# A change to a kernel

A Trainium2 kernel in raw Bass. Each change is traced through the code before it is run; then its result is given, and at the end why.

## The inputs

From the reference program:

~~~python
kernel_name = 'mk_adj_ffn_d1_adj_r2_e8e964'
~~~

The reference program's inputs, by name, type and shape:

~~~text
x: float32 [32, 256, 128]
adj: float32 [32, 256, 256]
nodemask: float32 [32, 256]
L0_gnn_W: float32 [128, 128]
L0_gnn_b: float32 [128]
L0_gnn_a1: float32 [128]
L0_gnn_a2: float32 [128]
L0_gnn_att_b: float32 []
L0_ffn_gate_w: float32 [128, 16]
L0_ffn_gate_b: float32 [16]
L0_ffn_w1: float32 [16, 128, 256]
L0_ffn_b1: float32 [16, 256]
L0_ffn_w2: float32 [16, 256, 128]
L0_ffn_b2: float32 [16, 128]
L0_ffn_gamma: float32 [128]
L0_ffn_beta: float32 [128]
~~~

## The kernel

This version passes the check below. Parts that the changes do not touch are left out, as marked.

~~~python
from contextlib import ExitStack
import concourse.bass as bass
from concourse import mybir
F32 = mybir.dt.float32
BF16 = mybir.dt.bfloat16
I32 = mybir.dt.int32
U32 = mybir.dt.uint32
ALU = mybir.AluOpType
ACT = mybir.ActivationFunctionType
AX = mybir.AxisListType.X
P = 128
D = 128
GRAPHS, NODES = 32, 256
TPG = NODES // P
PAIRS = GRAPHS // 2
TPP = 2 * TPG
TILES = GRAPHS * TPG
TOKENS = GRAPHS * NODES
XCHUNKS = ((0, 4), (4, 16), (16, 32), (32, 48), (48, 64))
TPX = max(hi - lo for lo, hi in XCHUNKS)
EXPERTS, HID, TOPK = 16, 256, 2
FC = HID // P
BT = 256
TPB = BT // P
IN_RING = 8
RING = 4
NBLK = -(-(TOKENS * TOPK // BT + EXPERTS) // IN_RING) * IN_RING
BTURNS = NBLK // IN_RING
CAP = TOKENS + BT
PAD_ROW = EXPERTS * CAP
TO, WEIGHT, FIRST = D, D + 1, D + 2
RW = D + 3
B1, B2 = HID + FC * D, HID + FC * D + FC
WCOLS = B2 + D
HA = D + 2
GT = 4
GROUPS = TILES // GT
CRING = 4
CTURNS = GROUPS // CRING
DVE_FROM = 3
LOOP_FROM, LOOP_TO = 4, PAIRS - 2
SCATTERS = TPP * TOPK
EPS = 1e-5
def begun(turn, ago=1):
    return not isinstance(turn, int) or turn >= ago
def valid(pair):
    return not isinstance(pair, int) or 0 <= pair < PAIRS
def build(nc, x, adj, nodemask, gnn_w, gnn_b, gnn_a1, gnn_a2, att_b, gate_w, gate_b, experts, gamma, beta, out):
    ctx = ExitStack()
    with ctx:
        def sb(name, shape, dt=F32):
            return ctx.enter_context(nc.sbuf_tensor(name, shape, dt))
        def sem(name):
            return ctx.enter_context(nc.semaphore(name))
        sorted_x = nc.dram_tensor("sorted_x", (PAD_ROW + BT, RW), F32, kind="Internal").ap()
        token_y = nc.dram_tensor("token_y", (TOKENS * TOPK, D), F32, kind="Internal").ap()
        ident = sb("ident", [P, P])
        before = sb("before", [P, P], BF16)
# ... lines 59 to 62 left out
        iota_e = sb("iota_e", [P, EXPERTS])
# ... lines 64 to 75 left out
        gate_w_sb = sb("gate_w_sb", [D, EXPERTS])
        gate_b_bc = sb("gate_b_bc", [P, EXPERTS])
        gamma_bc = sb("gamma_bc", [P, D])
        beta_bc = sb("beta_bc", [P, D])
        mask_t = sb("mask_t", [P, TILES])
        mask_sq = sb("mask_sq", [P, TILES])
        xmid = sb("xmid", [P, TILES, D])
        mv1 = sb("mv1", [P, TILES, 2])
        rs1 = sb("rs1", [P, TILES])
# ... lines 85 to 93 left out
        den = sb("den", [P, 4, 2, TPG])
        st2 = sb("st2", [P, TPP, 6])
        mv2 = sb("mv2", [P, TPP, 2])
        rs2 = sb("rs2", [P, 4, TPP])
        lead = sb("lead", [P, TPP])
        xrow = sb("xrow", [P, 2, TOPK, TPP, RW])
        xn2 = sb("xn2", [P, TPP, D])
        xn2T = sb("xn2T", [P, TPP * P])
        logits = sb("logits", [P, TPP, EXPERTS])
        m8 = sb("m8", [P, TPP, 8])
        i8 = sb("i8", [P, TPP, 8], U32)
        onehot = sb("onehot", [P, TPP, TOPK, EXPERTS])
        chosen = sb("chosen", [P, TPP, EXPERTS], BF16)
        count = sb("count", [P, EXPERTS])
        row_of = sb("row_of", [P, TPP, EXPERTS])
        picked = sb("picked", [P, TPP, TOPK, EXPERTS])
        rows = sb("rows", [P, 2, TPP, TOPK], I32)
        cnt_i = sb("cnt_i", [P, 2, EXPERTS], I32)
        nblk = sb("nblk", [P, EXPERTS])
# ... lines 113 to 123 left out
        y_row = sb("y_row", [P, RING, TPB], I32)
        got = sb("got", [P, CRING, GT, TOPK, D])
        y = sb("y", [P, CRING, GT, D])
        st3 = sb("st3", [P, CRING, GT, 6])
# ... lines 128 to 131 left out
        psum = ctx.enter_context(nc.psum_tensor("psum", [P, 8, 512], F32))
# ... lines 133 to 135 left out
        h_v = h_ps[:, 0:TPG * HA].rearrange("p (t c) -> p t c", c=HA)
        gate_v = route_ps[:, 0:TPP * EXPERTS].rearrange("p (t e) -> p t e", e=EXPERTS)
        rank_v = route_ps[:, TPP * EXPERTS:2 * TPP * EXPERTS].rearrange("p (t e) -> p t e", e=EXPERTS)
        total_v = route_ps[:, 2 * TPP * EXPERTS:(2 * TPP + 1) * EXPERTS]
        weights_in, consts_in, late_in = sem("weights_in"), sem("consts_in"), sem("late_in")
        const_done = sem("const_done")
        pool_step, dve_step = sem("pool_step"), sem("dve_step")
# ... lines 143 to 147 left out
        adjT_g, h_g, s1_done, h_sb_g, sig_g, att_g = (
            sem("adjT_g"), sem("h_g"), sem("s1_done"), sem("h_sb_g"), sem("sig_g"), sem("att_g"))
        agg_g, xmid_done = sem("agg_g"), sem("xmid_done")
        stats2, rstd2_done, xn2_done, xrow_done = sem("stats2"), sem("rstd2_done"), sem("xn2_done"), sem("xrow_done")
        x_kept = sem("x_kept")
        x2T_done, x2T_copied, gate_done = sem("x2T_done"), sem("x2T_copied"), sem("gate_done")
        chosen_done, rank_done, rows_done = sem("chosen_done"), sem("rank_done"), sem("rows_done")
        scattered = [sem(f"scattered{p}") for p in range(2)]
        fill_done, table_cols, table_ps, table_done, filled = (
# ... lines 157 to 165 left out
        res_out = [sem(f"res_out{q}") for q in range(CRING)]
        pool_passed, dve_passed, sp_passed = sem("pool_passed"), sem("dve_passed"), sem("sp_passed")
        def free_after(i, slot):
            return 16 * SCATTERS * ((i - slot) // 2)
        x_v = x.rearrange("g (t p) c -> p (g t) c", p=P)
        out_v = out.rearrange("g (t p) c -> p (g t) c", p=P)
        adj_v = adj.rearrange("g (t p) n -> g p t n", p=P)
        token_v = token_y.rearrange("(t p k) c -> p t k c", p=P, k=TOPK)
        block = ctx.enter_context(nc.Block())
        @block.sync
        def _(sp):
# ... lines 177 to 183 left out
            def load_adj(i):
                for p in range(2):
                    if begun(i):
                        sp.wait_ge(adjT_g, 2 * i + p - 1)
                    sp.dma_start(adj_in[:, p, :, :], adj_v[2 * i + p, :, :, :]).then_inc(adj_in_s[p], 16)
            load_adj(0)
            for dst, src in ((gate_w_sb[:, :], gate_w), (gate_b_bc[:, :], gate_b.partition_broadcast(P)),
                             (gamma_bc[:, :], gamma.partition_broadcast(P)),
                             (beta_bc[:, :], beta.partition_broadcast(P))):
# ... lines 193 to 198 left out
            for e in range(0, EXPERTS, 2):
                row = sp.value_load(fill_row[0:1, e:e + 1], min_val=0, max_val=PAD_ROW - BT)
                sp.dma_start(sorted_x[bass.ds(row, BT), :].rearrange("(p t) c -> p t c", t=TPB),
                             pad_rows[:, :, :]).then_inc(filled, 16)
            sp.wait_ge(table_done, 1)
            def load_block(k, q):
                b = k * IN_RING + q
                entry = sp.value_load(tab[0:1, bass.ds(b, 1)], min_val=0, max_val=PAD_ROW * EXPERTS + EXPERTS - 1)
                e = (entry & (EXPERTS - 1)).with_bounds(min_val=0, max_val=EXPERTS - 1)
                row = (entry >> (EXPERTS.bit_length() - 1)).with_bounds(min_val=0, max_val=PAD_ROW)
                if begun(k):
                    sp.wait_ge(yb_done, b - IN_RING + 1)
                    sp.sem_inc(sp_passed, 1)
                sp.dma_start(wb[:, q, :], experts[bass.ds(e, 1), :, :].rearrange("a p c -> p (a c)")
                             ).then_inc(block_in[q], 16)
                if not begun(k) and q == 0:
                    sp.wait_ge(filled, 16 * (EXPERTS + 1))
                    sp.wait_ge(scattered[0], 16 * SCATTERS * PAIRS // 2)
                    sp.wait_ge(scattered[1], 16 * SCATTERS * PAIRS // 2)
                sp.dma_start(xb[:, q, :, :], sorted_x[bass.ds(row, BT), :].rearrange("(p t) c -> p t c", t=TPB)
                             ).then_inc(block_in[q], 16)
            for q in range(IN_RING):
# ... lines 221 to 226 left out
            def load_group(k, q):
                g = k * CRING + q
                if begun(k):
                    sp.wait_ge(added, g - CRING + 1)
                sp.dma_start(got[:, q, :, :, :], token_v[:, bass.ds(g * GT, GT), :, :]).then_inc(got_in[q], 16)
            for q in range(CRING):
                load_group(0, q)
            with sp.Fori(1, CTURNS) as k:
                for q in range(CRING):
                    load_group(k, q)
            for q in range(CRING):
                sp.wait_ge(res_out[q], 16 * CTURNS)
        @block.gpsimd
        def _(pool):
            g = nc.gpsimd
            g.memset(ident[:, :], 0.0).then_inc(pool_step, 1)
            g.memset(before[:, :], 1.0).then_inc(pool_step, 1)
            g.memset(pad_rows[:, :, :], 0.0).then_inc(pool_step, 1)
            g.memset(ones[:, :], 1.0).then_inc(const_done, 1)
            g.memset(ones_f[:, :], 1.0).then_inc(const_done, 1)
            g.memset(neg_half[:, :], -0.5).then_inc(const_done, 1)
            g.memset(eps_t[:, :], EPS).then_inc(const_done, 1)
            for k in range(TOPK):
                g.memset(xrow[:, :, k, :, FIRST], 1.0 - k).then_inc(const_done, 1)
            pool.wait_ge(pool_step, 3)
            g.affine_select(out=ident[:, :], in_=ident[:, :], compare_op=ALU.not_equal, fill=1.0, base=0,
                            pattern=[[-1, P]], channel_multiplier=1).then_inc(const_done, 1)
            g.affine_select(out=before[:, :], in_=before[:, :], compare_op=ALU.is_gt, fill=0.0, base=0,
                            pattern=[[1, P]], channel_multiplier=-1).then_inc(const_done, 1)
            for dst, pattern, base, by_partition in (
                    (iota_e[:, :], [[1, EXPERTS]], 0, 0), (iota_p[:, :], [[0, 1]], 0, 1),
                    (first_row[:, :], [[CAP, EXPERTS]], 0, 0), (result_row[:, :, :], [[1, TOPK], [2 * P, TILES]], 0, 2),
                    (pad_rows[:, :, TO], [[2, TPB]], 2 * TOKENS, 2 * TPB)):
                g.iota(dst, pattern=pattern, base=base, channel_multiplier=by_partition,
                       allow_small_or_imprecise_dtypes=True).then_inc(const_done, 1)
            def rstd1_of(c):
                lo, hi = XCHUNKS[c]
                pool.wait_ge(stats1, c + 1)
                g.tensor_scalar(rs1[:, lo:hi], mv1[:, lo:hi, 1], EPS, None, ALU.add).then_inc(pool_step, 1)
                g.tensor_scalar(shift1[:, 0, lo:hi], mv1[:, lo:hi, 0], -1.0, None, ALU.mult).then_inc(pool_step, 1)
                pool.wait_ge(pool_step, 3 + 3 * c + 2)
                g.tensor_tensor(rstd1[:, lo:hi], rs1[:, lo:hi], neg_half[:, 0:hi - lo], ALU.pow).then_inc(pool_step, 1)
                pool.wait_ge(pool_step, 3 + 3 * c + 3)
                g.tensor_tensor(shift1[:, 1, lo:hi], shift1[:, 0, lo:hi], rstd1[:, lo:hi], ALU.mult
                                ).then_inc(rstd1_done, (hi - lo) // TPP)
            def rstd2(i):
                pool.wait_ge(stats2, i + 1)
                g.tensor_tensor(rs2[:, 1, :], rs2[:, 0, :], neg_half[:, 0:TPP], ALU.pow).then_inc(pool_step, 1)
                pool.wait_ge(pool_step, 3 + 3 * len(XCHUNKS) + i + 1)
                g.tensor_tensor(rs2[:, 3, :], rs2[:, 2, :], rs2[:, 1, :], ALU.mult).then_inc(rstd2_done, 1)
            def scatter(slot, tiles):
                for t in tiles:
                    for k in range(TOPK):
                        pool.indirect_dma_start(
                            sorted_x, bass.IndirectOffsetOnAxis(ap=rows[:, slot, t, k:k + 1], axis=0),
                            xrow[:, slot, k, t, :], None).then_inc(scattered[slot], 16)
            def turn(m, slot):
                if valid(m - 3):
                    pool.wait_ge(xrow_done, m - 2)
                    pool.wait_ge(rows_done, m - 2)
                    pool.sem_inc(pool_passed, 1)
                    scatter(slot, range(TPP - 1))
                if valid(m - 1):
                    rstd2(m - 1)
                if valid(m - 3):
                    scatter(slot, range(TPP - 1, TPP))
            for c in range(len(XCHUNKS)):
                rstd1_of(c)
            for m in range(1, LOOP_FROM):
                turn(m, (m - 3) % 2)
            with pool.Fori(0, (LOOP_TO - LOOP_FROM) // 2) as j:
                for s in range(2):
                    turn(LOOP_FROM + 2 * j + s, (LOOP_FROM + s - 3) % 2)
            for m in range(LOOP_TO, PAIRS + 3):
                turn(m, (m - 3) % 2)
            with pool.Fori(0, NBLK // RING) as k:
                for q in range(RING):
                    pool.wait_ge(yb_done, k * RING + q + 1)
                    pool.sem_inc(pool_passed, 1)
                    for t in range(TPB):
                        pool.indirect_dma_start(
                            token_y, bass.IndirectOffsetOnAxis(ap=y_row[:, q, t:t + 1], axis=0), yb[:, q, t, :], None,
                            bounds_check=TOKENS * TOPK - 1, oob_is_err=False).then_inc(yb_out[q], 16)
            def finish(k, q):
                i = k * CRING + q
                pool.wait_ge(z_done, i + 1)
                g.tensor_tensor(z[:, q, :, :], z[:, q, :, :], gamma_bc[:, None, :].broadcast_to([P, GT, D]), ALU.mult
                                ).then_inc(scaled, 1)
                if begun(k):
                    pool.wait_ge(res_out[q], 16 * k)
                pool.wait_ge(scaled, i + 1)
                g.tensor_tensor(res[:, q, 0:DVE_FROM, :], z[:, q, 0:DVE_FROM, :], xmid[:, bass.ds(i * GT, DVE_FROM), :],
                                ALU.add).then_inc(res_done, 1)
            for q in range(CRING):
                finish(0, q)
            with pool.Fori(1, CTURNS) as k:
                for q in range(CRING):
                    finish(k, q)
        @block.scalar
        def _(act):
            for c, (lo, hi) in enumerate(XCHUNKS):
                if c == 1:
                    act.wait_ge(weights_in, 16 * 6)
                act.dma_start(xmid[:, lo:hi, :], x_v[:, lo:hi, :]).then_inc(x_in[c], 16)
            def norm1(i):
                act.wait_ge(rstd1_done, i + 1)
                if begun(i):
                    act.wait_ge(xT_done, i)
                for t in range(TPP):
                    tile = bass.ds(i * TPP + t, 1)
                    last = act.activation(xn[:, t, :], xmid[:, tile, :].rearrange("p a c -> p (a c)"), ACT.Identity,
                                          bias=shift1[:, 1, tile], scale=rstd1[:, tile])
                last.then_inc(xn_done, 1)
            def transposed2(i):
                act.wait_ge(x2T_done, i + 1)
                if begun(i):
                    act.wait_ge(gate_done, i)
                act.copy(xn2T[:, :], xT_ps).then_inc(x2T_copied, 1)
            def keep(i, slot):
                if begun(i, 2):
                    act.wait_ge(scattered[slot], free_after(i, slot))
                act.copy(xrow[:, slot, :, :, TO], result_row[:, :, bass.ds(i * TPP, TPP)])
                act.copy(xrow[:, slot, :, :, 0:D], xn2[:, None, :, :].broadcast_to([P, TOPK, TPP, D])).then_inc(x_kept, 1)
            def weigh(i, slot):
                act.wait_ge(chosen_done, i + 1)
                for k in range(TOPK):
                    last = act.activation(xrow[:, slot, k, :, WEIGHT], lead[:, :], ACT.Sigmoid, scale=1.0 - 2.0 * k)
                last.then_inc(xrow_done, 1)
            def transposed(i):
                act.wait_ge(xT_done, i + 1)
                if begun(i):
                    act.wait_ge(h_g, 2 * i)
                act.copy(xnT[:, :], xT_ps).then_inc(xT_copied, 1)
            def keep_h(i, p, slot):
                act.wait_ge(h_g, 2 * i + p + 1)
                if begun(i, 2):
                    act.wait_ge(agg_g, 2 * i + p - 3)
                act.copy(h_sb[:, slot, p, :, :], h_v).then_inc(h_sb_g, 1)
            def sigmoids(i, slot):
                act.wait_ge(s1_done, i + 1)
                for p in range(2):
                    act.wait_ge(h_sb_g, 2 * i + p + 1)
                    if begun(i):
                        act.wait_ge(att_g, 2 * i + p - 1)
                    for t in range(TPG):
                        last = act.activation(sig[:, p, t, :], s1_ps[:, p * NODES:(p + 1) * NODES], ACT.Sigmoid,
                                              bias=h_sb[:, slot, p, t, HA - 1:HA])
                    last.then_inc(sig_g, 1)
            def norm2(i):
                act.wait_ge(rstd2_done, i + 1)
                if begun(i):
                    act.wait_ge(x2T_done, i)
                    act.wait_ge(x_kept, i)
                for t in range(TPP):
                    last = act.activation(xn2[:, t, :], xmid[:, bass.ds(i * TPP + t, 1), :].rearrange("p a c -> p (a c)"),
                                          ACT.Identity, bias=rs2[:, 3, t:t + 1], scale=rs2[:, 1, t:t + 1])
                last.then_inc(xn2_done, 1)
            def turn(m, slot):
                if valid(m - 2):
                    transposed2(m - 2)
                if valid(m + 1):
                    keep_h(m + 1, 0, 1 - slot)
                if valid(m + 2):
                    norm1(m + 2)
                if valid(m + 1):
                    keep_h(m + 1, 1, 1 - slot)
                    sigmoids(m + 1, 1 - slot)
                if valid(m - 2):
                    keep(m - 2, slot)
                if valid(m + 2):
                    transposed(m + 2)
                if valid(m - 2):
                    weigh(m - 2, slot)
                if valid(m - 1):
                    norm2(m - 1)
            act.wait_ge(const_done, 13)
# ... lines 403 to 412 left out
            for e in range(1, EXPERTS, 2):
                row = act.value_load(fill_row[0:1, e:e + 1], min_val=0, max_val=PAD_ROW - BT)
                act.dma_start(sorted_x[bass.ds(row, BT), :].rearrange("(p t) c -> p t c", t=TPB),
                              pad_rows[:, :, :]).then_inc(filled, 16)
            def relu(k, q):
                b = k * IN_RING + q
                act.wait_ge(l1_done, b + 1)
                if begun(k) or q >= RING:
                    act.wait_ge(l2_done, b - RING + 1)
                for c in range(FC):
                    last = act.activation(hid[:, q % RING, c, :], psum[:, 2 + q % 2, c * BT:(c + 1) * BT], ACT.Relu,
                                          bias=wb[:, q, B1 + c:B1 + c + 1])
                last.then_inc(hid_done, 1)
                if begun(k) or q >= RING:
                    act.wait_ge(yb_done, b - RING + 1)
                for t in range(TPB):
# ... lines 429 to 436 left out
            def deviation(k, q):
                act.wait_ge(y_done, k * CRING + q + 1)
                act.activation(rs3[:, q, 0, :], mv3[:, q, :, 1], ACT.Sqrt, bias=eps_t[:, :]).then_inc(std_done, 1)
            def normalise(k, q):
                g = k * CRING + q
                act.wait_ge(shift_done, g + 1)
                if begun(k):
                    act.wait_ge(res_done, g - CRING + 1)
                    act.wait_ge(dve_added, g - CRING + 1)
                for t in range(GT):
                    last = act.activation(z[:, q, t, :], y[:, q, t, :], ACT.Identity, bias=rs3[:, q, 2, t:t + 1],
                                          scale=rs3[:, q, 1, t:t + 1])
                last.then_inc(z_done, 1)
            def store_group(k, q):
                g = k * CRING + q
                act.wait_ge(res_done, g + 1)
                act.wait_ge(dve_added, g + 1)
                act.dma_start(out_v[:, bass.ds(g * GT, GT), :], res[:, q, :, :]).then_inc(res_out[q], 16)
            for q in range(CRING):
                deviation(0, q)
                normalise(0, q)
            store_group(0, 0)
            with act.Fori(1, CTURNS) as k:
                for q in range(CRING):
                    deviation(k, q)
                    normalise(k, q)
                    if q < CRING - 1:
                        store_group(k - 1, q + 1)
                    else:
                        store_group(k, 0)
            for q in range(1, CRING):
                store_group(CTURNS - 1, q)
        @block.vector
        def _(dve):
            v = nc.vector
            steps = [0]
            def step(instruction):
                instruction.then_inc(dve_step, 1)
                steps[0] = steps[0] + 1
                return steps[0]
            def setup():
                dve.wait_ge(weights_in, 16 * 6)
                v.tensor_copy(a1_bc[:, :], vec[:, 0:1].broadcast_to([P, P])).then_inc(setup_dve, 1)
                v.tensor_tensor(vec[:, 3:4], vec[:, 0:1], vec[:, 1:2], ALU.add).then_inc(setup_dve, 1)
                v.memset(h_bias[:, D:D + 1], 1.0).then_inc(setup_dve, 1)
                v.memset(w_aug[:, D:D + 1], 0.0).then_inc(setup_dve, 1)
# ... lines 483 to 488 left out
                v.tensor_copy(u1_bc[:, :], psum[:, 0, 2 * P:3 * P]).then_inc(setup_dve, 1)
                v.tensor_tensor(h_bias[:, D + 1:D + 2], psum[0:1, 0, P + 1:P + 2], att_b_sb[:, :], ALU.add
                                ).then_inc(setup_dve, 1)
                dve.wait_ge(dve_step, n)
                step(v.tensor_tensor(mask_sq[:, :], mask_t[:, :], mask_t[:, :], ALU.mult))
            def stats_of(c):
                lo, hi = XCHUNKS[c]
                dve.wait_ge(x_in[c], 16)
                if c:
                    dve.wait_ge(stats1, c)
                for t in range(lo, hi):
                    n = step(v.bn_stats(st1[:, t - lo, :], xmid[:, t, :]))
                dve.wait_ge(dve_step, n)
                for t in range(lo, hi):
                    last = v.bn_aggr(mv1[:, t, :], st1[:, t - lo, :])
                last.then_inc(stats1, 1)
            def attend(i, p, t):
                if t == 0:
                    dve.wait_ge(adjT_g, 2 * i + p + 1)
                    dve.wait_ge(sig_g, 2 * i + p + 1)
                    if begun(i):
                        dve.wait_ge(agg_g, 2 * i + p - 1)
                last = v.scalar_tensor_tensor(
                    out=att[:, p, t, :], in0=adjT_ps[:, p, t * NODES:(t + 1) * NODES],
                    scalar=mask_t[:, bass.ds((2 * i + p) * TPG + t, 1)], in1=sig[:, p, t, :], op0=ALU.mult, op1=ALU.mult)
                if t == TPG - 1:
                    last.then_inc(att_g, 1)
            def by_graph(cols, i):
                return cols[:, bass.ds(i * TPP, TPP)].rearrange("p (g t) -> p g t", t=TPG)
            def attention_and_residual(m):
                i, res, now = m - 1, valid(m - 1), valid(m)
                if res:
                    dve.wait_ge(agg_g, 2 * i + 2)
                    n = step(v.tensor_tensor(den[:, 0, :, :], agg_v[:, :, :, D], by_graph(mask_t, i), ALU.mult))
                if now:
                    attend(m, 0, 0)
                if res:
                    dve.wait_ge(dve_step, n)
                    n = step(v.tensor_scalar(den[:, 1, :, :], den[:, 0, :, :], 1e-8, None, ALU.add))
                if now:
                    attend(m, 0, 1)
                if res:
                    dve.wait_ge(dve_step, n)
                    n = step(v.reciprocal(den[:, 2, :, :], den[:, 1, :, :]))
                if now:
                    attend(m, 1, 0)
                if res:
                    dve.wait_ge(dve_step, n)
                    n = step(v.tensor_tensor(den[:, 3, :, :], den[:, 2, :, :], by_graph(mask_sq, i), ALU.mult))
                if now:
                    attend(m, 1, 1)
                if res:
                    dve.wait_ge(dve_step, n)
                    for t in range(TPP):
                        row = xmid[:, bass.ds(i * TPP + t, 1), :].rearrange("p a c -> p (a c)")
                        ins = v.scalar_tensor_tensor(out=row, in0=agg_v[:, t // TPG, t % TPG, 0:D],
                                                     scalar=den[:, 3, t // TPG, t % TPG:t % TPG + 1],
                                                     in1=row, op0=ALU.mult, op1=ALU.add)
                    ins.then_inc(xmid_done, 1)
            def variance_and_route(m):
                i, var, now = m - 1, valid(m - 1), valid(m - 2)
                if var:
                    dve.wait_ge(xmid_done, i + 1)
                    dve.sem_inc(dve_passed, 1)
                    for t in range(TPP):
                        n = step(v.bn_stats(st2[:, t, :], xmid[:, bass.ds(i * TPP + t, 1), :].rearrange("p a c -> p (a c)")))
                if now:
                    dve.wait_ge(gate_done, m - 1)
                    n = step(v.tensor_tensor(logits[:, :, :], gate_v, gate_b_bc[:, None, :].broadcast_to([P, TPP, EXPERTS]),
                                             ALU.add))
                if now:
                    dve.wait_ge(dve_step, n)
                    dve.sem_inc(dve_passed, 1)
                    for t in range(TPP):
                        n = step(v.max(m8[:, t, :], logits[:, t, :]))
                if var:
                    dve.wait_ge(dve_step, n - TPP if now else n)
                    dve.sem_inc(dve_passed, 1)
                    for t in range(TPP):
                        n = step(v.bn_aggr(mv2[:, t, :], st2[:, t, :]))
                if now:
                    dve.wait_ge(dve_step, n - TPP if var else n)
                    dve.sem_inc(dve_passed, 1)
                    for t in range(TPP):
                        n = step(v.max_index(i8[:, t, :], m8[:, t, :], logits[:, t, :]))
                    if begun(m - 2):
                        dve.wait_ge(xrow_done, m - 2)
                    v.tensor_tensor(lead[:, :], m8[:, :, 0], m8[:, :, 1], ALU.subtract)
                if var:
                    dve.wait_ge(dve_step, n - TPP if now else n)
                    v.tensor_scalar(rs2[:, 2, :], mv2[:, :, 0], -1.0, None, ALU.mult)
                    v.tensor_scalar(rs2[:, 0, :], mv2[:, :, 1], EPS, None, ALU.add).then_inc(stats2, 1)
                if now:
                    dve.wait_ge(dve_step, n)
                    n = step(v.tensor_tensor(
                        onehot[:, :, :, :],
                        i8[:, :, 0:TOPK].rearrange("p t (k a) -> p t k a", a=1).broadcast_to([P, TPP, TOPK, EXPERTS]),
                        iota_e[:, None, None, :].broadcast_to([P, TPP, TOPK, EXPERTS]), ALU.is_equal))
                    dve.wait_ge(dve_step, n)
                    v.tensor_tensor(chosen[:, :, :], onehot[:, :, 0, :], onehot[:, :, 1, :], ALU.add).then_inc(chosen_done, 1)
            def place(i, slot):
                dve.wait_ge(rank_done, i + 1)
                n = step(v.tensor_tensor(row_of[:, :, :], rank_v, count[:, None, :].broadcast_to([P, TPP, EXPERTS]), ALU.add))
                dve.wait_ge(dve_step, n)
                step(v.tensor_tensor(count[:, :], count[:, :], total_v, ALU.add))
                n = step(v.tensor_tensor(picked[:, :, :, :], onehot[:, :, :, :],
                                         row_of[:, :, None, :].broadcast_to([P, TPP, TOPK, EXPERTS]), ALU.mult))
                if begun(i, 2):
                    dve.wait_ge(scattered[slot], free_after(i, slot))
                dve.wait_ge(dve_step, n)
                with nc.allow_low_precision(reason="whole numbers below 2**24 are summed in float32, then stored as int32"):
                    v.tensor_reduce(rows[:, slot, :, :], picked[:, :, :, :], axis=AX, op=ALU.add).then_inc(rows_done, 1)
            def turn(m, slot):
                attention_and_residual(m)
                variance_and_route(m)
                if valid(m - 2):
                    place(m - 2, slot)
            stats_of(0)
            setup()
            for c in range(1, len(XCHUNKS) - 1):
                stats_of(c)
            turn(0, 0)
            stats_of(len(XCHUNKS) - 1)
            turn(1, 1)
            per = steps[0]
            turn(2, 0)
            per = steps[0] - per
            turn(3, 1)
            base = steps[0]
            with dve.Fori(0, (LOOP_TO - LOOP_FROM) // 2) as j:
                for s in range(2):
                    steps[0] = base + j * (2 * per) + s * per
                    turn(LOOP_FROM + 2 * j + s, (LOOP_FROM + s) % 2)
            steps[0] = base + per * (LOOP_TO - LOOP_FROM)
            for m in range(LOOP_TO, PAIRS + 2):
                turn(m, m % 2)
            dve.wait_ge(dve_step, steps[0])
            v.tensor_copy(fill_row[:, :], count[:, :]).then_inc(fill_done, 1)
            n = step(v.scalar_tensor_tensor(out=past[:, 0, :], in0=count[:, :], scalar=float(BT - 1), in1=first_row[:, :],
                                            op0=ALU.add, op1=ALU.subtract))
            dve.wait_ge(dve_step, n)
            n = step(v.tensor_copy(cnt_i[:, 0, :], past[:, 0, :]))
            dve.wait_ge(dve_step, n)
            n = step(v.tensor_scalar(cnt_i[:, 1, :], cnt_i[:, 0, :], BT.bit_length() - 1, None, ALU.arith_shift_right))
            dve.wait_ge(dve_step, n)
            n = step(v.tensor_copy(nblk[:, :], cnt_i[:, 1, :]))
            dve.wait_ge(dve_step, n)
            n = step(v.tensor_tensor_scan(last_blk[:, :], ones_f[:, 0:EXPERTS], nblk[:, :], 0.0, ALU.mult, ALU.add))
            dve.wait_ge(dve_step, n)
            n = step(v.tensor_scalar(past[:, 0, :], last_blk[:, :], iota_p[:, :], None, ALU.is_le))
            dve.wait_ge(dve_step, n)
            step(v.tensor_reduce(blk[:, 0:1], past[:, 0, :], axis=AX, op=ALU.add))
            n = step(v.tensor_tensor(past[:, 1, :], past[:, 0, :], nblk[:, :], ALU.mult))
            dve.wait_ge(dve_step, n)
            n = step(v.tensor_reduce(blk[:, 1:2], past[:, 1, :], axis=AX, op=ALU.add))
            dve.wait_ge(dve_step, n)
            step(v.tensor_scalar(blk[:, 3:4], blk[:, 0:1], float(EXPERTS - 1), None, ALU.min))
            step(v.tensor_scalar(blk[:, 4:5], blk[:, 0:1], float(EXPERTS), None, ALU.is_lt))
            n = step(v.tensor_tensor(blk[:, 2:3], iota_p[:, :], blk[:, 1:2], ALU.subtract))
            dve.wait_ge(dve_step, n)
            n = step(v.scalar_tensor_tensor(out=blk[:, 5:6], in0=blk[:, 2:3], scalar=float(BT), in1=blk[:, 4:5],
                                            op0=ALU.mult, op1=ALU.mult))
            dve.wait_ge(dve_step, n)
            n = step(v.scalar_tensor_tensor(out=blk[:, 6:7], in0=blk[:, 0:1], scalar=float(CAP), in1=blk[:, 5:6],
                                            op0=ALU.mult, op1=ALU.add))
            dve.wait_ge(dve_step, n)
            v.scalar_tensor_tensor(out=blk[:, 7:8], in0=blk[:, 6:7], scalar=float(EXPERTS), in1=blk[:, 3:4],
                                   op0=ALU.mult, op1=ALU.add).then_inc(table_cols, 1)
            dve.wait_ge(table_ps, 1)
            v.tensor_copy(tab[:, :], psum[0:1, 0, 0:P]).then_inc(table_done, 1)
            def block_x(k, q):
                b, h = k * IN_RING + q, q % RING
                dve.wait_ge(xbT_ps_done, b + 1)
                if begun(k) or q >= RING:
                    dve.wait_ge(l1_done, b - RING + 1)
                v.tensor_copy(xbT[:, h, :], psum[:, q % 2, 0:BT]).then_inc(xbT_done, 1)
            def block_y(b, q, earlier):
                h = q % RING
                if begun(earlier):
                    dve.wait_ge(yb_out[h], 16 * TPB * earlier)
                dve.wait_ge(l2_done, b + 1)
                n = step(v.tensor_tensor(
                    yb[:, h, :, :], psum[:, 4 + q % 2, 0:TPB * D].rearrange("p (t c) -> p t c", c=D),
                    wb[:, q, None, B2:B2 + D].broadcast_to([P, TPB, D]), ALU.add))
                v.tensor_copy(y_row[:, h, :], xb[:, q, :, TO])
                dve.wait_ge(first_done, b + 1)
                dve.wait_ge(dve_step, n)
                for t in range(TPB):
                    last = v.scalar_tensor_tensor(out=yb[:, h, t, :], in0=yb[:, h, t, :],
                                                  scalar=xb[:, q, t, WEIGHT:WEIGHT + 1],
                                                  in1=x_first[:, h, t, :], op0=ALU.mult, op1=ALU.add)
                last.then_inc(yb_done, 1)
            def add_beta(k):
                tiles = xmid[:, bass.ds(k * GT, GT), :]
                v.tensor_tensor(tiles, tiles, beta_bc[:, None, :].broadcast_to([P, GT, D]), ALU.add)
            base = steps[0]
            def turn_b(k, q):
                block_x(k, q)
                b = k * IN_RING + q - 2
                steps[0] = base + b
                block_y(b, (q - 2) % IN_RING, k * (IN_RING // RING) + (q - 2) // RING)
# ... lines 690 to 702 left out
            for b in (NBLK - 2, NBLK - 1):
                block_y(b, b % IN_RING, b // RING)
            def add(k, q):
                dve.wait_ge(got_in[q], 16 * (k + 1))
                if begun(k):
                    dve.wait_ge(z_done, k * CRING + q - CRING + 1)
                v.tensor_tensor(y[:, q, :, :], got[:, q, :, 0, :], got[:, q, :, 1, :], ALU.add).then_inc(added, 1)
            def aggregate(q):
                for t in range(GT):
                    last = v.bn_aggr(mv3[:, q, t, :], st3[:, q, t, :])
                last.then_inc(y_done, 1)
            def stats(k, q):
                dve.wait_ge(added, k * CRING + q + 1)
                dve.sem_inc(dve_passed, 1)
                for t in range(GT):
                    step(v.bn_stats(st3[:, q, t, :], y[:, q, t, :]))
            def shift(g, q):
                dve.wait_ge(std_done, g + 1)
                n = step(v.reciprocal(rs3[:, q, 1, :], rs3[:, q, 0, :]))
                dve.wait_ge(dve_step, n)
                v.scalar_tensor_tensor(out=rs3[:, q, 2, :], in0=mv3[:, q, :, 0], scalar=-1.0, in1=rs3[:, q, 1, :],
                                       op0=ALU.mult, op1=ALU.mult).then_inc(shift_done, 1)
            def finish(k, q):
                g = k * CRING + q
                dve.wait_ge(scaled, g + 1)
                if begun(k):
                    dve.wait_ge(res_out[q], 16 * k)
                v.tensor_tensor(res[:, q, DVE_FROM:GT, :], z[:, q, DVE_FROM:GT, :],
                                xmid[:, bass.ds(g * GT + DVE_FROM, GT - DVE_FROM), :], ALU.add).then_inc(dve_added, 1)
            def turn_c(k, q):
                last_q = (q - 1) % CRING
                n = steps[0]
                add(k, q)
                dve.wait_ge(dve_step, n)
                dve.sem_inc(dve_passed, 1)
                aggregate(last_q)
                stats(k, q)
                shift(k * CRING + q - 1, last_q)
            add(0, 0)
            stats(0, 0)
            for q in range(1, CRING):
# ... lines 744 to 746 left out
            with dve.Fori(1, CTURNS) as k:
                for q in range(CRING):
                    steps[0] = base + ((k - 1) * CRING + q) * per
                    turn_c(k, q)
                    if q < CRING - 1:
                        finish(k - 1, q + 1)
                    else:
                        finish(k, 0)
            dve.wait_ge(dve_step, base + (GROUPS - CRING) * per)
# ... lines 756 to 761 left out
        def _(pe):
# ... lines 763 to 772 left out
            def transpose_x(i):
                pe.wait_ge(xn_done, i + 1)
                if begun(i, 4):
                    pe.wait_ge(x2T_copied, i - 3)
                for t in range(TPP):
                    last = tr(xT_ps[:, t * P:(t + 1) * P], xn[:, t, :], ident[:, :])
                last.then_inc(xT_done, 1)
            def transpose_adj(i):
                for p in range(2):
                    pe.wait_ge(adj_in_s[p], 16 * (i + 1))
                    if begun(i):
                        pe.wait_ge(att_g, 2 * i + p - 1)
                    for jt in range(TPG):
                        for it in range(TPG):
                            last = tr(adjT_ps[:, p, jt * NODES + it * P:jt * NODES + (it + 1) * P],
                                      adj_in[:, p, it, jt * P:(jt + 1) * P], ident[:, :])
                    last.then_inc(adjT_g, 1)
            def project(i):
                pe.wait_ge(xT_copied, i + 1)
                for p in range(2):
                    if begun(i) or p:
                        pe.wait_ge(h_sb_g, 2 * i + p)
                    for t in range(TPG):
# ... lines 796 to 798 left out
                    if p == 0:
                        last.then_inc(h_g, 1)
                        if begun(i):
                            pe.wait_ge(sig_g, 2 * i)
                        mm(s1_ps, u1_bc[:, :], xnT[:, :], start=True, stop=True).then_inc(s1_done, 1)
                last.then_inc(h_g, 1)
            def aggregate(i, slot):
                if begun(i):
                    pe.wait_ge(xmid_done, i)
                for p in range(2):
                    pe.wait_ge(h_sb_g, 2 * i + p + 1)
                    pe.wait_ge(att_g, 2 * i + p + 1)
                    for it in range(TPG):
                        for jt in range(TPG):
                            last = mm(agg_v[:, p, it, :], att[:, p, jt, it * P:(it + 1) * P], h_sb[:, slot, p, jt, 0:D + 1],
                                      start=(jt == 0), stop=(jt == TPG - 1))
                    last.then_inc(agg_g, 1)
            def transpose_x2(i, fronts):
                pe.wait_ge(xn2_done, i + 1)
                pe.wait_ge(xT_copied, fronts)
                for t in range(TPP):
                    last = tr(xT_ps[:, t * P:(t + 1) * P], xn2[:, t, :], ident[:, :])
                last.then_inc(x2T_done, 1)
            def gate(i):
                if not begun(i):
                    pe.wait_ge(late_in, 16 * 4)
                pe.wait_ge(x2T_copied, i + 1)
                if begun(i):
                    pe.wait_ge(rows_done, i)
                for t in range(TPP):
                    last = mm(gate_v[:, t, :], xn2T[:, t * P:(t + 1) * P], gate_w_sb[:, :], start=True, stop=True)
                last.then_inc(gate_done, 1)
            def rank(i):
                pe.wait_ge(chosen_done, i + 1)
                for t in range(TPP):
                    for s in range(t):
                        mm(rank_v[:, t, :], ones[:, :], chosen[:, s, :], start=(s == 0), stop=False)
                    mm(rank_v[:, t, :], before[:, :], chosen[:, t, :], start=(t == 0), stop=True)
                for t in range(TPP):
                    last = mm(total_v, ones[:, :], chosen[:, t, :], start=(t == 0), stop=(t == TPP - 1))
                last.then_inc(rank_done, 1)
            def turn(m, slot):
                if valid(m - 2):
                    transpose_x2(m - 2, m + 2 if not isinstance(m, int) else min(m + 2, PAIRS))
                if valid(m + 1):
                    project(m + 1)
                if valid(m - 2):
                    gate(m - 2)
                if valid(m):
                    aggregate(m, slot)
                if valid(m - 2):
                    rank(m - 2)
                if valid(m + 2):
                    transpose_x(m + 2)
                if valid(m + 1):
                    transpose_adj(m + 1)
# ... lines 855 to 865 left out
            def turn_x(k, q, early):
                pe.wait_ge(block_in[q], 32 * (k + 1))
                if not early:
                    pe.wait_ge(xbT_done, k * IN_RING + q - 1)
                for t in range(TPB):
                    last = tr(psum[:, q % 2, t * P:(t + 1) * P], xb[:, q, t, 0:D], ident[:, :])
                last.then_inc(xbT_ps_done, 1)
            def layer1(b, q, early):
                pe.wait_ge(xbT_done, b + 1)
                if not early:
                    pe.wait_ge(hid_done, b - 1)
                for c in range(FC):
                    last = mm(psum[:, 2 + q % 2, c * BT:(c + 1) * BT], wb[:, q, c * P:(c + 1) * P], xbT[:, q % RING, :],
                              start=True, stop=True)
                last.then_inc(l1_done, 1)
            def layer2(b, q, early):
                pe.wait_ge(hid_done, b + 1)
                if not early:
                    pe.wait_ge(yb_done, b - 1)
                for t in range(TPB):
                    for c in range(FC):
                        last = mm(psum[:, 4 + q % 2, t * D:(t + 1) * D], hid[:, q % RING, c, t * P:(t + 1) * P],
                                  wb[:, q, HID + c * D:HID + (c + 1) * D], start=(c == 0), stop=(c == FC - 1))
                last.then_inc(l2_done, 1)
# ... lines 890 to 904 left out
def kernel(x, adj, nodemask, L0_gnn_W, L0_gnn_b, L0_gnn_a1, L0_gnn_a2, L0_gnn_att_b, L0_ffn_gate_w, L0_ffn_gate_b,
# ... lines 906 to 923 left out
    args = [nc.dram_tensor(name, a.shape, F32, kind="ExternalInput").ap() for name, a in arrays.items()]
    out = nc.dram_tensor("out_dram", (GRAPHS, NODES, D), F32, kind="ExternalOutput").ap()
# ... lines 926 to 928 left out
~~~

## The check

Each version is built for the chip and then run in the instruction-level simulator with its race detector on. The run must end, and the outputs must be finite and agree with the reference within bounds. A version can fail by a data race, a semaphore race, a deadlock, NaN or inf, wrong values, a read of memory that it has not written, or a refusal by the build. The simulator fills memory that was never written with NaN and refuses most reads of bytes that still belong to an earlier tile. The race detector takes semaphore waits and drains, with what follows from them, as order. Queue order serves between TensorE's matmuls and transposes, except in the row-tile case below; on another engine it does not order a compute instruction's write after an earlier compute instruction's read, whatever the distance. It also counts as data races, when nothing orders them, two engines on one PSUM bank and 32-partition quadrant, reads included; two matmuls from different row tiles of one tiling mode into one bank and quadrant; and two Pool instructions in which different Q7 cores both read or both write the same 16 partitions, the cores being counted from each operand's start partition. A wait on an engine's compute instruction covers its earlier compute instructions. Most reads of SBUF or PSUM bytes last written under another tensor's name are refused, padding included.

## Change 1, to the kernel above

~~~diff
--- before.py
+++ after.py
@@ -545,47 +545,42 @@
                                                      scalar=den[:, 3, t // TPG, t % TPG:t % TPG + 1],
                                                      in1=row, op0=ALU.mult, op1=ALU.add)
                     ins.then_inc(xmid_done, 1)
-            def variance_and_route(m):
-                i, var, now = m - 1, valid(m - 1), valid(m - 2)
-                if var:
-                    dve.wait_ge(xmid_done, i + 1)
-                    dve.sem_inc(dve_passed, 1)
-                    for t in range(TPP):
-                        n = step(v.bn_stats(st2[:, t, :], xmid[:, bass.ds(i * TPP + t, 1), :].rearrange("p a c -> p (a c)")))
-                if now:
-                    dve.wait_ge(gate_done, m - 1)
-                    n = step(v.tensor_tensor(logits[:, :, :], gate_v, gate_b_bc[:, None, :].broadcast_to([P, TPP, EXPERTS]),
-                                             ALU.add))
-                if now:
-                    dve.wait_ge(dve_step, n)
-                    dve.sem_inc(dve_passed, 1)
-                    for t in range(TPP):
-                        n = step(v.max(m8[:, t, :], logits[:, t, :]))
-                if var:
-                    dve.wait_ge(dve_step, n - TPP if now else n)
-                    dve.sem_inc(dve_passed, 1)
-                    for t in range(TPP):
-                        n = step(v.bn_aggr(mv2[:, t, :], st2[:, t, :]))
-                if now:
-                    dve.wait_ge(dve_step, n - TPP if var else n)
-                    dve.sem_inc(dve_passed, 1)
-                    for t in range(TPP):
-                        n = step(v.max_index(i8[:, t, :], m8[:, t, :], logits[:, t, :]))
-                    if begun(m - 2):
-                        dve.wait_ge(xrow_done, m - 2)
-                    v.tensor_tensor(lead[:, :], m8[:, :, 0], m8[:, :, 1], ALU.subtract)
-                if var:
-                    dve.wait_ge(dve_step, n - TPP if now else n)
-                    v.tensor_scalar(rs2[:, 2, :], mv2[:, :, 0], -1.0, None, ALU.mult)
-                    v.tensor_scalar(rs2[:, 0, :], mv2[:, :, 1], EPS, None, ALU.add).then_inc(stats2, 1)
-                if now:
-                    dve.wait_ge(dve_step, n)
-                    n = step(v.tensor_tensor(
-                        onehot[:, :, :, :],
-                        i8[:, :, 0:TOPK].rearrange("p t (k a) -> p t k a", a=1).broadcast_to([P, TPP, TOPK, EXPERTS]),
-                        iota_e[:, None, None, :].broadcast_to([P, TPP, TOPK, EXPERTS]), ALU.is_equal))
-                    dve.wait_ge(dve_step, n)
-                    v.tensor_tensor(chosen[:, :, :], onehot[:, :, 0, :], onehot[:, :, 1, :], ALU.add).then_inc(chosen_done, 1)
+            def variance(i):
+                dve.wait_ge(xmid_done, i + 1)
+                dve.sem_inc(dve_passed, 1)
+                for t in range(TPP):
+                    n = step(v.bn_stats(st2[:, t, :], xmid[:, bass.ds(i * TPP + t, 1), :].rearrange("p a c -> p (a c)")))
+                dve.wait_ge(dve_step, n)
+                dve.sem_inc(dve_passed, 1)
+                for t in range(TPP):
+                    n = step(v.bn_aggr(mv2[:, t, :], st2[:, t, :]))
+                dve.wait_ge(dve_step, n)
+                if begun(i):
+                    dve.wait_ge(rstd2_done, i)
+                v.tensor_scalar(rs2[:, 2, :], mv2[:, :, 0], -1.0, None, ALU.mult)
+                v.tensor_scalar(rs2[:, 0, :], mv2[:, :, 1], EPS, None, ALU.add).then_inc(stats2, 1)
+            def route(i):
+                dve.wait_ge(gate_done, i + 1)
+                n = step(v.tensor_tensor(logits[:, :, :], gate_v, gate_b_bc[:, None, :].broadcast_to([P, TPP, EXPERTS]),
+                                         ALU.add))
+                dve.wait_ge(dve_step, n)
+                dve.sem_inc(dve_passed, 1)
+                for t in range(TPP):
+                    n = step(v.max(m8[:, t, :], logits[:, t, :]))
+                dve.wait_ge(dve_step, n)
+                dve.sem_inc(dve_passed, 1)
+                for t in range(TPP):
+                    n = step(v.max_index(i8[:, t, :], m8[:, t, :], logits[:, t, :]))
+                if begun(i):
+                    dve.wait_ge(xrow_done, i)
+                v.tensor_tensor(lead[:, :], m8[:, :, 0], m8[:, :, 1], ALU.subtract)
+                dve.wait_ge(dve_step, n)
+                n = step(v.tensor_tensor(
+                    onehot[:, :, :, :],
+                    i8[:, :, 0:TOPK].rearrange("p t (k a) -> p t k a", a=1).broadcast_to([P, TPP, TOPK, EXPERTS]),
+                    iota_e[:, None, None, :].broadcast_to([P, TPP, TOPK, EXPERTS]), ALU.is_equal))
+                dve.wait_ge(dve_step, n)
+                v.tensor_tensor(chosen[:, :, :], onehot[:, :, 0, :], onehot[:, :, 1, :], ALU.add).then_inc(chosen_done, 1)
             def place(i, slot):
                 dve.wait_ge(rank_done, i + 1)
                 n = step(v.tensor_tensor(row_of[:, :, :], rank_v, count[:, None, :].broadcast_to([P, TPP, EXPERTS]), ALU.add))
@@ -600,7 +595,10 @@
                     v.tensor_reduce(rows[:, slot, :, :], picked[:, :, :, :], axis=AX, op=ALU.add).then_inc(rows_done, 1)
             def turn(m, slot):
                 attention_and_residual(m)
-                variance_and_route(m)
+                if valid(m - 1):
+                    variance(m - 1)
+                if valid(m - 2):
+                    route(m - 2)
                 if valid(m - 2):
                     place(m - 2, slot)
             stats_of(0)
~~~

### Trace

1. The diff, in order.
 - Hunk 1a: `variance_and_route(m)` is removed. It interleaved the statistics of pair m-1 (`st2`, `mv2`, `rs2`) with the routing of pair m-2 (`logits`, `m8`, `i8`, `lead`, `onehot`, `chosen`).
 - Hunk 1b: `variance(i)` is added: `xmid_done`, four `bn_stats`, four `bn_aggr`, a new wait `rstd2_done >= i`, then two writes into `rs2[:, 2]` and `rs2[:, 0]` with `stats2`.
 - Hunk 1c: `route(i)` is added: `gate_done`, logits, max, max_index, the `xrow_done` wait, lead, onehot, chosen.
 - Hunk 2: `turn` calls `variance(m-1)`, then `route(m-2)`, then `place(m-2)`. All shapes and operands are as before.

2. Step counts. A middle turn has 4 `den` steps, 4 bn_stats, 1 logits, 4 max, 4 bn_aggr, 4 max_index, 1 onehot and 3 in `place`, 25 in all. The old block gave 4+1+4+4+4+1 = 18 and the new pair gives 8+10 = 18. `per` is measured in turn 2, where both halves run, and holds in the loop. `dve_passed` rises four times a turn in both forms, so those two tallies agree.

3. Vector's read-after-write chain inside `variance`. The wait on `n` after bn_stats covers all four `st2` writes, and the wait after bn_aggr covers `mv2`. Both `rs2` writers then read landed data. These waits are fuller than the old `n - TPP` ones.

4. Same-engine overwrites of `st2` and `mv2`. bn_stats of the next pair overwrites `st2`, whose readers were waited for by `dve_step`. `mv2` is read by two tensor_scalars that take no step. Before the next bn_aggr, the next turn's `den` chain waits on steps issued later, for example `dve.wait_ge(dve_step, n)` before `reciprocal`, and a wait on a later Vector instruction covers them. This closes.

5. `route` overwrites. `logits` is read by max_index, which is waited for before onehot. `m8` is also read by the `lead` subtract, which has no step; the onehot issued after it is stepped and waited for. `i8` is read by onehot, waited for. `onehot` is read by `picked`, and the wait on `n` before the `rows` reduce covers it. `lead` is read by ScalarE `weigh(i-1)`, and `dve.wait_ge(xrow_done, i)` covers that. `chosen` is read by TensorE `rank(i-1)`, covered by `rank_done` in the earlier `place`.

6. Routing PSUM. `gate(i)` waits `rows_done >= i` before it writes, the logits read waits `gate_done >= i + 1`, and `rank(i)` waits `chosen_done`. TensorE and Vector alternate on that bank as before.

7. Vector against Pool on `rs2[:, 0]` and `rs2[:, 2]`. Pool's `rstd2(i-1)` reads both planes and its last instruction increments `rstd2_done`. The new `dve.wait_ge(rstd2_done, i)` requires pairs 0..i-1, so these planes are closed.

8. Planes `rs2[:, 1]` and `rs2[:, 3]` have other parties. Pool writes them in `rstd2(i)` and ScalarE `norm2(i)` reads them: `bias=rs2[:, 3, t:t + 1], scale=rs2[:, 1, t:t + 1]`. There is one copy of each, without a slot. Question: what holds Pool's write for pair i behind ScalarE's read for pair i-1?
 Pool's `rstd2(i)` waits only `stats2 >= i + 1` before its pow. In the old code that increment followed `dve.wait_ge(gate_done, m - 1)`. Gate of pair m-2 = i-1 follows `x2T_copied`, then `x2T_done`, then `xn2_done >= i`, that is, `norm2(i-1)` complete. Now the gate wait sits in `route`, after the `stats2` increment.

9. First instance, i = 1, m = 2. ScalarE's turn 1 issues `keep_h(2, 0)`, `norm1(3)`, `keep_h(2, 1)`, `sigmoids(2)`, `transposed(3)`, then `norm2(0)`. `norm2(0)` waits `rstd2_done >= 1` and reads planes 1 and 3. Vector's turn 2 reaches `stats2` = 2 after these waits:
 - `agg_g >= 4`: TensorE turn 1, `aggregate(1)`.
 - `adjT_g >= 5` and `>= 6`: `transpose_adj(2)` at the end of TensorE turn 1; before it `transpose_x(3)` needs `xn_done >= 4`, which is `norm1(3)`.
 - `sig_g >= 5` and `>= 6`: `sigmoids(2)`.
 - `xmid_done >= 2`: its own.
 - `rstd2_done >= 1`: Pool finished pair 0.
 Every ScalarE instruction reached this way precedes `norm2(0)`. The `xn2_done` wait is in `transpose_x2(0)`, TensorE turn 2, which none of these needs.

10. Other routes to Pool. Pool turn 2 has no scatter since m-3 is negative, so only `stats2 >= 2` stands before the pow into `rs2[:, 1]`. The new wait makes matters clear: `rstd2_done >= 1` is the very signal that starts `norm2(0)`, not its end. The wait `pool_step` before the second Pool write orders Pool with itself only.

11. Middle trip, m = 6, i = 5. Pool waits `xrow_done >= 4`, which is `weigh(3)` in ScalarE turn 5. `norm2(4)` is issued right after `weigh(3)` and is not covered. `rows_done >= 4` is `place(3)` in Vector turn 5, which reaches TensorE `rank(3)` of turn 5; `transpose_x2(4)` is in turn 6. The gap persists. The last, i = 15, m = 16: no attend remains, and the waits `agg_g >= 32`, `xmid_done >= 16` and `rstd2_done >= 15` do not reach `norm2(14)` either.

12. Deadlock. `variance(i)` waits on Pool's `rstd2(i-1)`, in Pool turn m-1. Pool there needs `rows_done >= m - 3` and `xrow_done >= m - 3`, from earlier Vector and ScalarE turns. No cycle forms. `route` waits on gate(m-2), which needs `norm2(m-2)` and `rows_done >= m - 2`, again earlier work.

13. Weighing. Step accounting, Vector's own hazards and planes 0 and 2 hold. The removed order between ScalarE's reads of `rs2[:, 1]` and `rs2[:, 3]` for pair i-1 and Pool's writes for pair i has no substitute. The Trainium skill's overview page says engines run in parallel and synchronize only through semaphores, so nothing else gives it. A detector that goes by waits should report it from pair 1, whatever the timing; wrong values would need an unlucky schedule. The forecast is a data race on `rs2`.

Verdict before the run: it fails with a data race (chance of passing: 4 in 100).

### Result

The version failed with a data race.

~~~text
RaceCondition: Single-core race (core 0)
WRITE(rs2) without proper synchronization with prior op READ(rs2) which is Activation instruction #44, but this WRITE is only synchronized with Activation instructions through #42.
Prior Instruction I-1270 : ACT Activation wait:S[rstd2_done]>=1 out=[dt.float32@xn2_set:[[512, 128], [1, 128]]] in=[dt.float32@xmid_set:[[8192, 128], [1, 128]], dt.float32@rs2_set+12:[[16, 128], [1, 1]], dt.float32@rs2_set+4:[[16, 128], [1, 1]], 0] func=ActivationFunctionType.Identity 
Current Instruction I-787 :  PL TensorTensor wait:S[stats2]>=2 out=[dt.float32@rs2_set+4:[[16, 128], [1, 4]]] in=[dt.float32@rs2_set:[[16, 128], [1, 4]], dt.float32@neg_half_set:[[16, 128], [1, 4]]] op=AluOpType.pow  update:S[pool_step]++1
~~~

## Trying a fix

Step 9 found it. Pool's pow, I-787 with `stats2`>=2, is `rstd2(1)` writing `rs2[:, 1]`. I-1270, Activation #44, is a read in `norm2(0)`; Pool's order reaches only #42. Making Vector wait on `xn2_done` before `stats2` closes planes 1 and 3 too.

~~~diff
--- before.py
+++ after.py
@@ -557,5 +557,5 @@
                 dve.wait_ge(dve_step, n)
                 if begun(i):
-                    dve.wait_ge(rstd2_done, i)
+                    dve.wait_ge(xn2_done, i)
                 v.tensor_scalar(rs2[:, 2, :], mv2[:, :, 0], -1.0, None, ALU.mult)
                 v.tensor_scalar(rs2[:, 0, :], mv2[:, :, 1], EPS, None, ALU.add).then_inc(stats2, 1)
~~~

`xn2_done >= i` means that `norm2(i-1)` has ended, and that one waited for `rstd2_done >= i`, so all four planes are free before `stats2` releases Pool. The new risk is a deadlock, but `norm2(i-1)` sits in ScalarE turn m-1 and needs Vector and TensorE work only through turn m-1. Step counts stay as they are, and the later `xn2_done` increments follow the wait. A second, hidden race is the small remaining doubt. Chance of passing: 93 in 100.

The patched version passed the check.

The pass confirms that `xn2_done >= i` before `stats2` orders Pool behind `norm2(i-1)` without a deadlock or another reported race; the patched version was not run on a chip. It cures the fault. Vector's two writes needed only `rstd2_done`, so they are now ordered behind more than planes 0 and 2 require. `route` in the same turn is not held by more than before: its wait on the gate of pair i-1 already follows `xn2_done >= i`. A wait on `xn2_done` in Pool's `rstd2`, with `rstd2_done` kept in `variance`, would leave the two writes free of that order.

## Why change 1 failed

Before the change, `stats2` for pair i came after `dve.wait_ge(gate_done, m - 1)`, which through the gate's own inputs meant that `norm2(i-1)` had ended.

The deciding rule, which the message applies and the Trainium skill's overview states, is that only semaphores order two engines, and that unsynchronized access to one memory is a real hazard. A chip could normalise a pair with the next pair's scale or shift; how often was not measured.

The trace in hindsight. The forecast of a data race on `rs2` was right. Steps 8 and 9 decided it: the lost gate wait, then the first instance at i = 1. Recounted, the 18 steps of the old block and of the new pair, the 25 per turn and the four `dve_passed` increments hold, as do the waits in the m = 6 and m = 16 trips. The result confirms step 10, that waiting on `rstd2_done` orders nothing after `norm2`. The pass of the patched version supports step 12's finding of no cycle, the count in step 2 and the orders in steps 3 to 7, with step 7's wait now implied by `xn2_done`. The races in later pairs from step 11 were not run, as the check stopped at pair 1.

To carry over. When interleaved stages are split and a signal moves ahead of another stage's wait, trace what that wait implied for every reader of reused buffers the signalled engine overwrites, including planes the signalling engine does not write itself.
